# A change to a kernel

A Trainium2 kernel in Tile. Each change is traced through the code before it is run; then its result is given, and at the end why.

## The inputs

From the reference program:

~~~python
kernel_name = 'mk_macaron_d4_jaxref_r8_22bfd1'
~~~

The reference program's inputs, by name, type and shape:

~~~text
L0_attn_x: float32 [4, 1024, 128]
L0_attn_qkv_w: float32 [128, 384]
L0_attn_qkv_b: float32 [384]
L0_attn_out_w: float32 [128, 128]
L0_attn_out_b: float32 [128]
L0_attn_g_attn: float32 [128]
L0_attn_b_attn: float32 [128]
L0_attn_g1: float32 [128]
L0_attn_b1: float32 [128]
L0_attn_g2: float32 [128]
L0_attn_b2: float32 [128]
L0_attn_w_ctx: float32 [128, 128]
L0_attn_w_x: float32 [128, 128]
L0_attn_b_inl: float32 [128]
L0_attn_ff_w1: float32 [128, 512]
L0_attn_ff_b1: float32 [512]
L0_attn_ff_w2: float32 [512, 128]
L0_attn_ff_b2: float32 [128]
L0_ffn_w_gate: float32 [352, 128]
L0_ffn_w_up: float32 [352, 128]
L0_ffn_w_down: float32 [128, 352]
L1_attn_W_qkv: float32 [128, 384]
L1_attn_b_qkv: float32 [384]
L1_attn_W_out: float32 [128, 128]
L1_attn_b_out: float32 [128]
L1_ffn_gate_w: float32 [8, 128]
L1_ffn_gate_up_proj: float32 [8, 1024, 128]
L1_ffn_down_proj: float32 [8, 128, 512]
L2_attn_W_qkv: float32 [128, 384]
L2_attn_W_out: float32 [128, 128]
L2_ffn_shared_w1: float32 [512, 128]
L2_ffn_shared_w2: float32 [128, 512]
L2_ffn_experts_w1: float32 [8, 512, 128]
L2_ffn_experts_w2: float32 [8, 128, 512]
L2_ffn_gate_w: float32 [8, 128]
L3_attn_Wq: float32 [128, 128]
L3_attn_Wk: float32 [128, 128]
L3_attn_Wv: float32 [128, 128]
L3_attn_Wo: float32 [128, 128]
L3_ffn_w1_w: float32 [512, 128]
L3_ffn_w1_s: float32 [512]
L3_ffn_w2_w: float32 [512, 128]
L3_ffn_w2_s: float32 [512]
L3_ffn_h1_w: float32 [512, 512]
L3_ffn_h1_s: float32 [512]
L3_ffn_h2_w: float32 [512, 512]
L3_ffn_h2_s: float32 [512]
L3_ffn_w3_w: float32 [128, 512]
L3_ffn_w3_s: float32 [128]
~~~

## The kernel

This version passes the check below. Parts that the changes do not touch are left out, as marked.

~~~python
import math
from contextlib import ExitStack
import numpy as np
import concourse.bacc as bacc
import concourse.bass as bass
import concourse.tile as tile
from concourse import mybir
from concourse.bass_utils import run_bass_kernel_spmd
from concourse.masks import make_identity
F32 = mybir.dt.float32
I32 = mybir.dt.int32
BF16 = mybir.dt.bfloat16
# ... lines 13 to 17 left out
P = 128
B, S, D = 4, 1024, 128
H, HD = 16, 8
NG = 4
BLK = 512
TPB = BLK // P
NBLK = B * S // BLK
NT = S // P
# ... lines 26 to 28 left out
E = 8
FF = 512
NC = FF // P
TT = 512
NTT = (2 * B * S - E) // TT + E
CHUNK = 16
# ... lines 35 to 66 left out
        np.arange(0, HD, 2, dtype=np.float32) / np.float32(HD)
# ... lines 68 to 77 left out
def _layout(a):
# ... lines 79 to 110 left out
    o["gates"] = np.concatenate([a["L1_ffn_gate_w"].T, a["L2_ffn_gate_w"].T], 1)
    def experts(up, dn):
        rows = np.concatenate([up.transpose(0, 2, 1), down(dn).reshape(P, -1, FF).transpose(1, 0, 2)], 2)
        return rows.reshape(-1, rows.shape[-1])
    o["l1f_w"] = experts(a["L1_ffn_gate_up_proj"], a["L1_ffn_down_proj"])
    o["l2f_w"] = experts(a["L2_ffn_experts_w1"], a["L2_ffn_experts_w2"])
    o["l2s_w"] = experts(a["L2_ffn_shared_w1"][None], a["L2_ffn_shared_w2"][None])
    o["l2a_w"] = np.concatenate([a["L2_attn_W_qkv"], a["L2_attn_W_out"]], 1)
    o["rope"] = _rope_tables()
    o["l3a_w"] = np.concatenate([a[f"L3_attn_W{n}"].T for n in "qkvo"], 1)
    def wide(w):
        return w.reshape(w.shape[0], NC, P).transpose(2, 1, 0).reshape(P, -1)
# ... lines 123 to 132 left out
    o["l3f_s"] = np.concatenate(
        [_columns(a[f"L3_ffn_{n}_s"]) for n in ("w1", "w2", "h1", "h2", "w3")], 1
    )
    return {k: np.ascontiguousarray(v) for k, v in o.items()}
# ... lines 137 to 144 stand in the diff
    def __init__(self, ctx, tc, ins, out):
# ... lines 146 to 151 stand in the diff
        self.constants()
        self.load_x()
        self.load_weights()
        self.rows_in = tc.dram_tile([NTT * TT, D], F32, name="rows_in")
        self.rows_out = tc.dram_tile([NTT * TT, D], F32, name="rows_out")
        self.clear_rows()
    def big(self):
        return self.ps_big.tile([P, 2, BLK], F32, tag="big", name="big")
    def one(self, name="one"):
        return self.ps_one.tile([P, BLK], F32, tag="one", name=name)
    def acc(self):
        return self.one("acc")
    def tr(self):
        return self.one("tr")
    def constants(self):
        nc, c = self.nc, self.const
# ... lines 168 to 177 left out
        self.ones = c.tile([P, 1], F32, name="ones")
        nc.gpsimd.memset(self.ones, 1.0)
        self.below = c.tile([P, P], F32, name="below")
# ... lines 181 to 185 left out
        self.earlier = c.tile([P, P + E], F32, name="earlier")
        same, early = self.earlier[:, P:], self.earlier[:, :P].rearrange("p (t e) -> p t e", e=E)
# ... lines 188 to 199 left out
        self.tile_at, self.expert_at, self.lane = (
            c.tile([P, n], F32, name=name) for n, name in ((NTT, "tile_at"), (E, "expert_at"), (1, "lane"))
        )
        for t, step, up in ((self.tile_at, TT, 0), (self.expert_at, P, 0), (self.lane, 0, 1)):
            nc.gpsimd.iota(
                t, pattern=[[step, t.shape[-1]]], base=0, channel_multiplier=up,
# ... lines 206 to 221 left out
        self.order = c.tile([P, E], F32, name="order")
        nc.gpsimd.iota(
            self.order, pattern=[[-1, E]], base=E, channel_multiplier=0,
            allow_small_or_imprecise_dtypes=True,
        )
        self.neg_half = c.tile([P, TPB], F32, name="neg_half")
# ... lines 228 to 234 stand in the diff
        self.x = []
        for blk in range(NBLK):
            t = self.const.tile([P, TPB, D], F32, name=f"x{blk}", tag=f"x{blk}")
            self.nc.sync.dma_start(
                out=t,
                in_=self.ins["x"][blk * BLK : (blk + 1) * BLK, :].rearrange("(t p) d -> p t d", p=P),
            )
            self.x.append(t)
            if blk == 0:
                self.fp4_weights()
# ... lines 245 to 251 stand in the diff
        n = 16
        with self.tc.tile_pool(name="clear", bufs=1, side="right", reuse_waits="tile") as pool:
            zero = pool.tile([P, n * D], F32, name="zero")
            self.nc.gpsimd.memset(zero, 0.0)
            for at in range(0, NTT * TT, n * P):
                m = min(n, NTT * TT // P - at // P)
                self.nc.sync.dma_start(
                    out=self.rows_in[at : at + m * P, :].rearrange("(p k) d -> p (k d)", k=m), in_=zero[:, : m * D]
                )
    def bring(self, layer):
        side, names = WIDE[layer]
        stack = self.wide[layer] = ExitStack()
        pool = stack.enter_context(self.tc.tile_pool(name=layer, bufs=1, side=side, reuse_waits="tile"))
        for name in names:
            setattr(self, name, self.load(name, pool))
    def drop(self, layer):
        self.wide.pop(layer).close()
    def layernorm(self, dst, src):
        nc = self.nc
        st = self.small.tile([P, TPB, 6], F32, tag="ln_st", name="ln_st")
        mv = self.small.tile([P, TPB, 2], F32, tag="ln_mv", name="ln_mv")
        ve = self.small.tile([P, TPB], F32, tag="ln_ve", name="ln_ve")
        rs = self.small.tile([P, TPB], F32, tag="ln_rs", name="ln_rs")
        for i in range(TPB):
            nc.vector.bn_stats(st[:, i, :], src[:, i, :])
        for i in range(TPB):
            nc.vector.bn_aggr(mv[:, i, :], st[:, i, :])
        nc.vector.tensor_scalar(ve, mv[:, :, 1], LN_EPS, None, ALU.add)
        nc.gpsimd.tensor_tensor(rs, ve, self.neg_half, ALU.pow)
        for i in range(TPB):
            nc.vector.tensor_scalar(
                dst[:, i, :], src[:, i, :], mv[:, i, 0:1], rs[:, i : i + 1], ALU.subtract, ALU.mult
            )
    def transposed(self, tiles):
        ps = self.tr()
        for i, t in enumerate(tiles):
# ... lines 288 to 294 stand in the diff
        if dst is None:
            dst = pool.tile([P, BLK], F32, tag="xnT", name="xnT", bufs=2)
        self.nc.scalar.copy(dst, ps)
        return dst
    def residual(self, blk, yT, base=None):
        ps = self.transposed([yT[:, bass.ts(i, P)] for i in range(TPB)])
        x = self.x[blk]
        self.nc.vector.tensor_tensor(
            x, ps.rearrange("p (t d) -> p t d", d=D), x if base is None else base, ALU.add
        )
    def fp4(self, pool, src, p, n):
        nc, v = self.nc, self.nc.vector
        nb = n // FP4_BLOCK
        def t(tag, shape=(P, n)):
            return pool.tile(list(shape), F32, tag=f"fp4_{tag}{n}", name=f"fp4_{tag}")[:p]
        def blocks(a):
            return a.rearrange("p (b k) -> p b k", k=FP4_BLOCK)
        def spread(a):
            return a.unsqueeze(2).to_broadcast([p, nb, FP4_BLOCK])
        top, scale, half, inv = (t(x, (P, nb)) for x in ("top", "scale", "half", "inv"))
        y, a, w, q = (t(x) for x in "yawq")
        v.tensor_reduce(top, blocks(src), AX.X, ALU.max, apply_absolute_value=True)
        v.tensor_scalar(scale, top, 1.0 / 6.0, 1e-12, ALU.mult, ALU.max)
        v.reciprocal(inv, scale)
        v.tensor_scalar(half, scale, 0.5, None, ALU.mult)
        nc.gpsimd.tensor_tensor(blocks(y), blocks(src), spread(inv), ALU.mult)
# ... lines 321 to 334 left out
    def fp4_weights(self):
# ... lines 336 to 338 left out
        with self.tc.tile_pool(name="fp4w", bufs=1) as pool:
# ... lines 340 to 351 left out
    def l0_ffn(self, side):
        nc = self.nc
        with self.tc.tile_pool(name="l0f", bufs=2, side=side, reuse_waits="tile") as pool:
            for blk in range(NBLK):
                xn = pool.tile([P, TPB, D], F32, tag="xn", name="xn")
                self.layernorm(xn, self.x[blk])
                xq = self.fp4(pool, xn.rearrange("p t d -> p (t d)"), P, BLK)
                ps = self.transposed([xq[:, bass.ts(i, P)] for i in range(TPB)])
                xqT = pool.tile([P, BLK], F32, tag="xqT", name="xqT")
                nc.scalar.copy(xqT, ps)
                out = self.acc()
                for pair in range(TPB // 2):
                    h = pool.tile([P, 2, I0], F32, tag="h", name="h")
                    for i in range(2):
                        tok = bass.ts(2 * pair + i, P)
# ... lines 367 to 374 left out
                        nc.vector.tensor_tensor(h[:, i, :], sg, gu[:, 1, :I0], ALU.mult)
                    hq = self.fp4(pool, h.rearrange("p i f -> p (i f)"), P, 2 * I0)
                    for i in range(2):
                        ps = self.transposed([hq[:, i * I0 + c * C0 : i * I0 + (c + 1) * C0] for c in range(4)])
                        hqT = pool.tile([C0, 4, P], F32, tag="hqT", name="hqT")
                        nc.scalar.copy(hqT.rearrange("p c t -> p (c t)"), ps[:C0, :])
                        for c in range(4):
                            nc.tensor.matmul(
                                out[:, bass.ts(2 * pair + i, D)], lhsT=hqT[:, c, :], rhs=self.wdT[:, c, :],
                                start=c == 0, stop=c == 3,
# ... lines 385 to 390 stand in the diff
            self.nc.gpsimd.memset(t, 0.0)
        self.vas = [pool.tile([P, NT, VW], F32, tag=f"va{k}", name=f"va{k}", bufs=1) for k in range(2)]
        for t in self.vas:
            self.nc.gpsimd.memset(t, 1.0)
    def values(self, va, xnT, wv, bv):
        nc = self.nc
        for t4 in range(0, NT, TPB):
            ps = self.acc()
            for i in range(TPB):
                nc.tensor.matmul(
                    ps[:, bass.ts(i, D)], lhsT=xnT[:, bass.ts(t4 + i, P)], rhs=wv, start=True, stop=True
                )
            for i in range(TPB):
                nc.vector.tensor_tensor(
                    va[:, t4 + i, : H * (HD + 1)].rearrange("p (h d) -> p h d", d=HD + 1)[:, :, :HD],
                    ps[:, bass.ts(i, D)].rearrange("p (h d) -> p h d", d=HD),
                    bv.rearrange("p (h d) -> p h d", d=HD),
                    ALU.add,
                )
    def maxima(self, pool, out, mx, xnT, g, wqk, vecs, causal):
# ... lines 411 to 413 left out
        for half in range(S // BLK):
            cols = bass.ts(half, BLK)
# ... lines 416 to 423 left out
        for t in range(NT):
            n = (t + 1) * P if causal else S
            for c in range(0, n, BLK):
                w = min(n - c, BLK)
                diag = causal and c + w == n
                for pair in range(2):
                    heads = (2 * pair, 2 * pair + 1)
                    ps = self.big()
                    for j, i in enumerate(heads):
                        rows = slice(32 * i, 32 * i + 32)
# ... lines 434 to 447 left out
        first = TPB if causal else 0
        nc.vector.tensor_tensor(mx[:, first:, :, HD], part[:, first:, 0, :], part[:, first:, 1, :], ALU.min)
        qm = pool.tile([P, S], F32, tag="qm", name="qm", bufs=2)
        for half in range(S // BLK):
# ... lines 452 to 455 left out
    def weighted(self, pool, at, va, g, kT, qm, causal):
        nc = self.nc
        waiting = None
        for qb in range(S // BLK):
# ... lines 460 to 467 left out
            for kc in range(nk):
# ... lines 469 to 471 left out
                for pair in (1, 0):
                    for i in (2 * pair, 2 * pair + 1):
                        rows = slice(32 * i, 32 * i + 32)
# ... lines 475 to 505 left out
    def softmax_attention(self, pool, w, vecs, bv, causal, begin, end):
        wqk, wv = w[:, : 2 * H * 32], w[:, 2 * H * 32 : 2 * H * 32 + D]
        done, ats, steps, ends = {}, {}, 0, []
        def all_maxima():
            nonlocal steps
            for n in range(B * NG):
                b, g = divmod(n, NG)
                if g == 0:
                    xnT = begin(b)
                    self.values(self.vas[b % 2], xnT, wv, bv)
                    ats[b] = pool.tile([P, NT, D], F32, tag="at", name="at", bufs=2)
# ... lines 517 to 522 left out
        for n in range(B * NG):
# ... lines 524 to 527 left out
            kT, qm, _ = done.pop(n)
# ... lines 529 to 532 left out
            if g == NG - 1:
# ... lines 534 to 536 left out
                ends = [end(b, ats.pop(b))]
        for e in ends:
            for _ in e:
                pass
    def projected(self, pool, at, half, w, bias=None):
        nc = self.nc
        ps = self.transposed([at[:, half * TPB + i, :] for i in range(TPB)])
        aT = pool.tile([P, BLK], F32, tag="aT", name="aT", bufs=1)
        nc.scalar.copy(aT, ps)
        ps = self.acc()
        nc.tensor.matmul(ps, lhsT=w, rhs=aT, start=True, stop=True)
        yT = pool.tile([P, BLK], F32, tag="yT", name="yT", bufs=2)
        if bias is None:
            nc.scalar.copy(yT, ps)
# ... lines 551 to 553 left out
    def l1_attn(self, side):
        w, vecs = self.l1a_w, self.l1a_v
        with self.tc.tile_pool(name="l1a", bufs=2, side=side, reuse_waits="tile") as pool:
            self.attention_tiles(pool)
            def begin(b):
                xnT = pool.tile([P, S], F32, tag="xnT", name="xnT")
                for half in range(2):
                    self.normed(pool, 2 * b + half, xnT[:, bass.ts(half, BLK)])
                return xnT
            def end(b, at):
# ... lines 564 to 569 stand in the diff
        nc = self.nc
        w, vecs, w2 = self.l0a_w, self.l0a_v, self.l0a_w2
        at_col = iter(range(2 * NG, vecs.shape[1]))
        out_b, g_attn, b_attn, g1, b1, g2, b2, b_inl, ff_b2 = (
            vecs[:, c : c + 1] for c in (next(at_col) for _ in range(9))
        )
        ff_b1 = [vecs[:, c : c + 1] for c in at_col]
        w_ctx, w_x, ff_w1, ff_w2 = w2[:, :D], w2[:, D : 2 * D], w2[:, 2 * D : 2 * D + FF], w2[:, 2 * D + FF :]
        def affine(pool, z, g, b, dst=None, tag="lnT"):
            zn = pool.tile([P, TPB, D], F32, tag="zn", name="zn", bufs=2)
            self.layernorm(zn, z)
            ps = self.transposed([zn[:, i, :] for i in range(TPB)])
            if dst is None:
                dst = pool.tile([P, BLK], F32, tag=tag, name=tag, bufs=2)
            nc.vector.tensor_scalar(dst, ps, g, b, ALU.mult, ALU.add)
            return dst
        with self.tc.tile_pool(name="l0a", bufs=2, side=side, reuse_waits="tile") as pool:
            self.attention_tiles(pool)
            zs_of = {}
            def begin(b):
                xnT = pool.tile([P, S], F32, tag="xnT", name="xnT")
                zs_of[b] = []
                for half in range(2):
                    z = pool.tile([P, TPB, D], F32, tag="z", name="z", bufs=4)
                    self.layernorm(z, self.x[2 * b + half])
                    affine(pool, z, g_attn, b_attn, xnT[:, bass.ts(half, BLK)])
                    zs_of[b].append(z)
                return xnT
            def end(b, at):
                zs = zs_of.pop(b)
                ctxs, xss = [], []
                for half in range(2):
                    ctx = self.projected(pool, at, half, w[:, -D:], out_b)
# ... lines 603 to 609 left out
                for it in range(NUM_ITERS):
                    for half in range(2):
                        xs, vs = xss[half], vss[half]
# ... lines 613 to 622 left out
                        else:
                            nc.vector.tensor_tensor(u, u, vs, ALU.subtract)
                            nc.vector.scalar_tensor_tensor(vs, u, DT, vs, ALU.mult, ALU.add)
                        nc.vector.scalar_tensor_tensor(xs, vs, DT, xs, ALU.mult, ALU.add)
                        yield
                for half in range(2):
                    z = zs[half]
                    ps = self.transposed([xss[half][:, bass.ts(i, P)] for i in range(TPB)])
                    nc.vector.tensor_tensor(z, ps.rearrange("p (t d) -> p t d", d=D), z, ALU.add)
                    hT = affine(pool, z, g2, b2)
                    nc.gpsimd.tensor_tensor(z, z, self.x[2 * b + half], ALU.add)
                    gT = pool.tile([P, NC, BLK], F32, tag="gT", name="gT", bufs=1)
                    for pair in range(NC // 2):
                        ps = self.big()
                        for j in range(2):
                            nc.tensor.matmul(
                                ps[:, j, :], lhsT=ff_w1[:, bass.ts(2 * pair + j, P)], rhs=hT, start=True, stop=True
# ... lines 640 to 643 left out
                    ps = self.acc()
                    for c in range(NC):
                        nc.tensor.matmul(
                            ps, lhsT=ff_w2[:, bass.ts(c, D)], rhs=gT[:, c, :], start=c == 0, stop=c == NC - 1
                        )
                    yT = pool.tile([P, BLK], F32, tag="yT", name="yT", bufs=2)
                    nc.vector.tensor_scalar(yT, ps, ff_b2, None, ALU.add)
# ... lines 651 to 660 stand in the diff
        key = lg
        if not from_logits:
            top, total, key = t("top", (n,)), t("total", (n,)), t("probs", (n, E))
            v.tensor_reduce(top, lg, AX.X, ALU.max)
            v.tensor_tensor(key, lg, spread(top), ALU.subtract)
            nc.scalar.activation(key, key, AF.Exp)
            v.tensor_reduce(total, key, AX.X, ALU.add)
            v.reciprocal(total, total)
            v.tensor_tensor(key, key, spread(total), ALU.mult)
        def best(tag, key):
            m, mark, at = t(f"m{tag}", (n,)), t(f"mark{tag}", (n, E)), t(f"at{tag}", (n,))
            v.tensor_reduce(m, key, AX.X, ALU.max)
            v.tensor_tensor(mark, key, spread(m), ALU.is_equal)
            v.tensor_tensor(mark, mark, order, ALU.mult)
            v.tensor_reduce(at, mark, AX.X, ALU.max)
            v.tensor_tensor(mark, mark, spread(at), ALU.is_equal)
            return m, mark
        m1, mark1 = best(1, key)
# ... lines 679 to 685 stand in the diff
            v.tensor_scalar(w1, w2, 1.0, None, ALU.add)
            v.reciprocal(w1, w1)
            v.tensor_scalar(w1, w1, 0.5, None, ALU.mult)
            v.tensor_tensor(w2, w2, w1, ALU.mult)
        else:
            v.tensor_tensor(w2, m1, m2, ALU.add)
# ... lines 692 to 702 stand in the diff
            for key, m in (("left", E), ("end", E), ("total", 1), ("experts", NTT)):
                state[key] = t(key, (m,))
                nc.gpsimd.memset(state[key], 0.0)
        left, end, total, experts = (state[k] for k in ("left", "end", "total", "experts"))
# ... lines 707 to 721 stand in the diff
        v.tensor_tensor(new, count, left, ALU.subtract)
        v.tensor_scalar(new, new, 0.0, 1.0 / TT, ALU.max, ALU.mult)
        v.tensor_scalar(new, new, 0.5 - 0.5 / TT, WHOLE, ALU.add, ALU.add)
        v.tensor_scalar(new, new, WHOLE, float(TT), ALU.subtract, ALU.mult)
        before = t("before", (E, E))
        v.tensor_tensor(before, self.less, spread(new, E), ALU.mult)
        v.tensor_reduce(at, before, AX.X, ALU.add)
        v.tensor_scalar(at, at, total, None, ALU.add)
        v.tensor_tensor(to, at, new, ALU.add)
        jump, shift = (t(x, (E,)) for x in ("jump", "shift"))
        v.tensor_tensor(jump, at, end, ALU.subtract)
        v.tensor_tensor(shift, end, left, ALU.subtract)
        row = t("row", (n, E))
        v.tensor_tensor(row, rank, spread(left), ALU.is_ge)
# ... lines 736 to 742 stand in the diff
        v.tensor_copy(rows, found)
        own, upto = t("own", (NTT, E)), t("upto", (NTT, E))
        tiles = self.tile_at.unsqueeze(2).to_broadcast([P, NTT, E])
        v.tensor_tensor(own, tiles, spread(at, NTT), ALU.is_ge)
        v.tensor_tensor(upto, tiles, spread(to, NTT), ALU.is_lt)
        v.tensor_tensor(own, own, upto, ALU.mult)
        v.tensor_tensor(own, own, spread(self.expert_at, NTT), ALU.mult)
        owner = t("owner", (NTT,))
        v.tensor_reduce(owner, own, AX.X, ALU.add)
        state["experts"] = t("experts", (NTT,))
        v.tensor_tensor(state["experts"], experts, owner, ALU.add)
        opened = t("opened", (E,))
        v.tensor_scalar(opened, new, 0.0, None, ALU.is_gt)
        v.tensor_tensor(to, to, end, ALU.subtract)
        v.tensor_tensor(to, to, opened, ALU.mult)
        state["end"] = t("end", (E,))
        v.tensor_tensor(state["end"], end, to, ALU.add)
        v.tensor_tensor(count, new, count, ALU.subtract)
        state["left"] = t("left", (E,))
        v.tensor_tensor(state["left"], left, count, ALU.add)
        last = t("last", (1,))
# ... lines 764 to 814 stand in the diff
        def fetch(j):
            w = pool.tile([P, width], F32, tag="w", name="w", bufs=2)
# ... lines 817 to 823 stand in the diff
            )
            for put in puts:
                self.tc.add_manual_dep(got.ins, put.ins.name, SYNC, reason="its rows")
            ps = self.transposed([xr[:, i, :] for i in range(TPB)])
            xT = pool.tile([P, TT], F32, tag="xT", name="xT", bufs=2)
            nc.scalar.copy(xT, ps)
            return w, xT
        def leave(j, out):
# ... lines 832 to 838 stand in the diff
            )
        ready = fetch(0)
        waiting = None
        for j in range(NTT):
            w, xT = ready
            if j + 1 < NTT:
                ready = fetch(j + 1)
            out = product(w, xT)
            if waiting:
# ... lines 848 to 874 stand in the diff
                def down(c):
                    nc.tensor.matmul(
                        out, lhsT=w[:, 2 * FF + c * D : 2 * FF + (c + 1) * D], rhs=hs[c],
                        start=c == 0, stop=c == NC - 1,
                    )
                for c in range(NC):
                    gu = self.big()
                    for j in range(2):
# ... lines 883 to 889 stand in the diff
                    if c:
                        down(c - 1)
# ... lines 892 to 902 stand in the diff
                def down(pair, h):
                    for j in range(2):
                        c = 2 * pair + j
                        nc.tensor.matmul(
                            out, lhsT=w[:, FF + c * D : FF + (c + 1) * D], rhs=h[:, j, :],
                            start=c == 0, stop=c == NC - 1,
                        )
                for pair in range(NC // 2):
                    ps = self.big()
                    for j in range(2):
                        nc.tensor.matmul(
                            ps[:, j, :], lhsT=w[:, bass.ts(2 * pair + j, P)], rhs=xT, start=True, stop=True
                        )
                    h = pool.tile([P, 2, BLK], F32, tag="h", name="h", bufs=3)
                    nc.scalar.activation(h, ps, AF.Silu)
                    if waiting:
                        down(*waiting)
                    waiting = (pair, h)
# ... lines 921 to 929 stand in the diff
        with self.tc.tile_pool(name="la", bufs=2, side=side, reuse_waits="tile") as pool:
            for b in range(B):
                xnT = pool.tile([P, S], F32, tag="xnT", name="xnT")
                for half in range(2):
                    self.normed(pool, 2 * b + half, xnT[:, bass.ts(half, BLK)])
# ... lines 935 to 937 left out
                for t2 in range(0, NT, 2):
                    ps = self.big()
                    for j in range(2):
                        nc.tensor.matmul(
                            ps[:, j, : 3 * D], lhsT=xnT[:, bass.ts(t2 + j, P)], rhs=w[:, : 3 * D],
                            start=True, stop=True,
                        )
                    nc.scalar.copy(va[:, t2 : t2 + 2, :D], ps[:, :, QK : 3 * D])
                    qk = ps[:, :, :QK]
                    if rope is not None:
                        turned = pool.tile([P, 2, QK], F32, tag="turned", name="turned")
                        part = pool.tile([P, 2, QK], F32, tag="part", name="part")
                        for j in range(2):
                            src, a, s = (
                                z[:, j, :QK].rearrange("p (s h d) -> p s h d", s=2, d=HD) for z in (ps, turned, part)
                            )
                            cos, sin = (
                                rope[:, k, t2 + j].unsqueeze(2).to_broadcast([P, 2, H, HD]) for k in range(2)
                            )
                            v.tensor_tensor(a, src, cos, ALU.mult)
                            lo, hi = slice(0, HD // 2), slice(HD // 2, HD)
                            for to, of in ((lo, hi), (hi, lo)):
                                v.tensor_tensor(s[..., to], src[..., of], sin[..., to], ALU.mult)
                        v.tensor_tensor(turned, turned, part, ALU.add)
                        qk = turned
                    ex = pool.tile([P, 2, QK], F32, tag="ex", name="ex")
# ... lines 964 to 969 stand in the diff
                        ps[:, : D + 1], lhsT=feat[:, t, D:], rhs=va[:, t, :], start=t == 0, stop=t == NT - 1
                    )
                kv = pool.tile([P, D + H], F32, tag="kv", name="kv")
                ksum = self.small.tile([P, 1], F32, tag="ksum", name="ksum")
                v.tensor_copy(ksum, ps[:, D : D + 1])
                v.tensor_tensor(kv[:, :D], ps[:, :D], self.heads[:, :D], ALU.mult)
                v.tensor_scalar(kv[:, D:], self.heads[:, D:], ksum, None, ALU.mult)
                at = pool.tile([P, NT, D], F32, tag="at", name="at")
                for half in range(2):
                    ps = self.transposed([feat[:, half * TPB + i, :D] for i in range(TPB)])
                    qT = pool.tile([P, BLK], F32, tag="qT", name="qT")
                    nc.scalar.copy(qT, ps)
                    num = self.big().rearrange("p j (t c) -> p (j t) c", t=2)
                    for i in range(TPB):
                        nc.tensor.matmul(
                            num[:, i, : D + H], lhsT=qT[:, bass.ts(i, P)], rhs=kv, start=True, stop=True
                        )
                    den = self.small.tile([P, TPB, H], F32, tag="den", name="den")
                    v.tensor_scalar(
                        den, num[:, :, D : D + H], 1e-6, None, ALU.add if rope is None else ALU.max
                    )
                    v.reciprocal(den, den)
                    v.tensor_tensor(
                        at[:, bass.ts(half, TPB), :].rearrange("p t (h d) -> p t h d", d=HD),
                        num[:, :, :D].rearrange("p t (h d) -> p t h d", d=HD),
                        den.unsqueeze(3).to_broadcast([P, TPB, H, HD]),
# ... lines 996 to 1001 stand in the diff
        self.linear_attention(side, self.l3a_w, None)
    def l3_ffn(self, side):
        nc = self.nc
        w, s = self.l3f_w, self.l3f_s
        w1, w2 = w[:, :FF], w[:, FF : 2 * FF]
# ... lines 1007 to 1010 left out
        with self.tc.tile_pool(name="l3f", bufs=2, side=side, reuse_waits="tile") as pool:
            for two in range(0, NBLK, 2):
                hs = []
                for blk in (two, two + 1):
                    xnT = self.normed(pool, blk)
                    h = pool.tile([P, NC, BLK], F32, tag="h", name="h", bufs=4)
                    for c in range(NC):
                        ps = self.big()
                        for j, m in enumerate((w1, w2)):
                            nc.tensor.matmul(ps[:, j, :], lhsT=m[:, bass.ts(c, P)], rhs=xnT, start=True, stop=True)
                        nc.scalar.activation(h[:, c, :], ps[:, 0, :], AF.Silu, scale=scale(0, c))
                        nc.vector.scalar_tensor_tensor(
# ... lines 1023 to 1028 stand in the diff
                        for pair in range(NC // 2):
                            ps = self.big()
                            for j in range(2):
                                for i in range(NC):
# ... lines 1033 to 1041 left out
                for z, blk in enumerate((two, two + 1)):
                    ps = self.acc()
                    for c in range(NC):
                        nc.tensor.matmul(
                            ps, lhsT=w3[:, bass.ts(c, D)], rhs=hs[z][:, c, :], start=c == 0, stop=c == NC - 1
                        )
                    yT = pool.tile([P, BLK], F32, tag="yT", name="yT", bufs=2)
                    nc.vector.tensor_scalar(yT, ps, scale(4, 0), 0.5, ALU.mult, ALU.mult)
                    self.residual(blk, yT)
    def store(self, blk):
        self.nc.sync.dma_start(
# ... lines 1053 to 1065 stand in the diff
    nc = bacc.Bacc("TRN2", target_bir_lowering=False, num_devices=1)
    ins = {
        k: nc.dram_tensor(f"in_{k}", v.shape, mybir.dt.from_np(v.dtype), kind="ExternalInput").ap()
        for k, v in arrays.items()
    }
    out = nc.dram_tensor("out", (B * S, D), F32, kind="ExternalOutput").ap()
    with tile.TileContext(nc) as tc, ExitStack() as ctx:
        _Kernel(ctx, tc, ins, out).run(steps)
    return nc
def kernel(**inputs):
# ... lines 1076 to 1078 left out
    return r.results[0]["out"].reshape(B, S, D)
~~~

## The check

Each version is built for the chip and then run in the instruction-level simulator with its race detector on. The run must end, and the outputs must be finite and agree with the reference within bounds. A version can fail by a data race, a semaphore race, a deadlock, NaN or inf, wrong values, a read of memory that it has not written, or a refusal by the build. The simulator fills memory that was never written with NaN and refuses most reads of bytes that still belong to an earlier tile. Tile gives a tile its slot at its first write; tiles of one tag take their slots in the order in which the code first writes them, while other ready work may be reordered; a deadlock over slots is found when the kernel is built.

## Change 1, to the kernel above

~~~diff
--- before.py
+++ after.py
@@ -137,8 +137,8 @@
 WIDE = {"l3f": ("right", ("l3f_w",))}
 STEPS = (
     ("l0_ffn", "left"), ("l0_attn", "right"), ("l0_ffn", "left"),
-    ("l1_ffn", "right"), ("l1_attn", "left"), ("l1_ffn", "right"),
-    ("l2_ffn", "left"), "+l3f", ("l2_attn", "right"), ("l2_ffn", "left"),
+    ("l1_ffn", "right", (4, 3, 1)), ("l1_attn", "left"), ("l1_ffn", "right", (4, 2, 2)),
+    ("l2_ffn", "left", (2, 2, 2, 2)), ("l2_attn", "right"), "+l3f", ("l2_ffn", "left", (4, 2, 2)),
     ("l3_ffn", "right"), ("l3_attn", "left"), ("l3_ffn", "right"), "-l3f",
 )
 class _Kernel:
@@ -146,6 +146,8 @@
         self.tc, self.nc, self.ins, self.out = tc, tc.nc, ins, out
         self.const = ctx.enter_context(tc.tile_pool(name="const", bufs=1))
         self.small = ctx.enter_context(tc.tile_pool(name="small", bufs=4))
+        self.mix = ctx.enter_context(tc.tile_pool(name="mix", bufs=2))
+        self.makers, self.follow = {}, None
         self.ps_big = ctx.enter_context(tc.tile_pool(name="ps_big", bufs=2, space=PSUM))
         self.ps_one = ctx.enter_context(tc.tile_pool(name="ps_one", bufs=4, space=PSUM))
         self.wide = {}
@@ -228,7 +230,7 @@
         nc.gpsimd.memset(self.neg_half, -0.5)
     def load(self, name, pool=None):
         src = self.ins[name]
-        t = (pool or self.const).tile(list(src.shape), src.dtype, name=name, tag=name)
+        t = (pool or self.const).tile(list(src.shape), src.dtype, name=name, tag=name, bufs=1)
         self.nc.sync.dma_start(out=t, in_=src)
         return t
     def load_x(self):
@@ -245,7 +247,7 @@
     def load_weights(self):
         for name in (
             "l0a_w", "l0a_bv", "l0a_v", "l0a_w2", "gates", "l1a_w", "l1a_bv", "l1a_v",
-            "l2a_w", "rope", "l3a_w", "l3f_s", "l2s_w",
+            "l2a_w", "rope", "l3a_w", "l3f_s",
         ):
             setattr(self, name, self.load(name))
     def clear_rows(self):
@@ -288,7 +290,16 @@
             n = t.shape[-1]
             self.nc.tensor.transpose(ps[:n, i * P : (i + 1) * P], t, self.ident)
         return ps
+    def need(self, *blocks):
+        for blk in blocks:
+            if blk in self.makers:
+                self.makers.pop(blk)()
+                self.done(blk)
+    def done(self, blk):
+        if self.follow:
+            self.follow(blk)
     def normed(self, pool, blk, dst=None):
+        self.need(blk)
         xn = pool.tile([P, TPB, D], F32, tag="xn", name="xn", bufs=2)
         self.layernorm(xn, self.x[blk])
         ps = self.transposed([xn[:, i, :] for i in range(TPB)])
@@ -385,6 +396,7 @@
                             )
                 x = self.x[blk].rearrange("p t d -> p (t d)")
                 nc.vector.scalar_tensor_tensor(x, out, 0.5, x, ALU.mult, ALU.add)
+                self.done(blk)
     def attention_tiles(self, pool):
         self.mxs = [pool.tile([P, NT, 4, 32], F32, tag=f"mx{k}", name=f"mx{k}", bufs=1) for k in range(2)]
         for t in self.mxs:
@@ -564,6 +576,7 @@
                 for half in range(2):
                     yT = self.projected(pool, at, half, w[:, -D:], vecs[:, 2 * NG : 2 * NG + 1])
                     self.residual(2 * b + half, yT)
+                    self.done(2 * b + half)
                     yield
             self.softmax_attention(pool, w, vecs, self.l1a_bv, False, begin, end)
     def l0_attn(self, side):
@@ -651,10 +664,12 @@
                     self.residual(2 * b + half, yT, z)
                     yield
             self.softmax_attention(pool, w, vecs, self.l0a_bv, True, begin, end)
-    def router(self, pool, lg, n, from_logits):
+    def router(self, pool, lg, n, from_logits, w1, w2):
         nc, v = self.nc, self.nc.vector
         def t(tag, shape):
-            return pool.tile([P, *shape], F32, tag=f"r_{tag}", name=f"r_{tag}")
+            size = CHUNK * (E if len(shape) > 1 else 1)
+            a = pool.tile([P, size], F32, tag=f"r_{tag}", name=f"r_{tag}", bufs=1)[:, : math.prod(shape)]
+            return a.rearrange("p (n e) -> p n e", e=E) if len(shape) > 1 else a
         def spread(a):
             return a.unsqueeze(2).to_broadcast([P, n, E])
         order = self.order.unsqueeze(1).to_broadcast([P, n, E])
@@ -679,7 +694,6 @@
         rest = t("rest", (n, E))
         v.scalar_tensor_tensor(rest, mark1, -1e30, key, ALU.mult, ALU.add)
         m2, mark2 = best(2, rest)
-        w1, w2 = t("w1", (n,)), t("w2", (n,))
         if from_logits:
             v.tensor_tensor(w2, m2, m1, ALU.subtract)
             nc.scalar.activation(w2, w2, AF.Exp)
@@ -692,11 +706,14 @@
             v.reciprocal(w2, w2)
             v.scalar_tensor_tensor(w1, m1, 0.5, w2, ALU.mult, ALU.mult)
             v.scalar_tensor_tensor(w2, m2, 0.5, w2, ALU.mult, ALU.mult)
-        return mark1, mark2, w1, w2
-    def placed(self, pool, marks, state, n):
+        return mark1, mark2
+    def placed(self, pool, marks, state, n, rows):
         nc, v = self.nc, self.nc.vector
+        kept = ("left", "end", "total", "experts")
         def t(tag, shape, dtype=F32):
-            return pool.tile([P, *shape], dtype, tag=f"p_{tag}", name=f"p_{tag}")
+            name = f"p_{tag}{n}" if n in shape[:1] or (2, n) == shape else f"p_{tag}"
+            name = name if tag not in kept else f"p_{tag}"
+            return pool.tile([P, *shape], dtype, tag=name, name=name, bufs=2 if tag in kept else 1)
         def spread(a, k=n):
             return a.unsqueeze(1).to_broadcast([P, k, E])
         if not state:
@@ -707,15 +724,16 @@
         mark = t("mark", (n, E))
         v.tensor_tensor(mark, *marks, ALU.add)
         flat = mark.rearrange("p t e -> p (t e)")
+        m = n * E
         ps = self.acc()
-        nc.tensor.matmul(ps[:, :1], lhsT=flat, rhs=self.ones, start=True, stop=True)
-        sums = t("sums", (P,))
-        v.tensor_copy(sums, ps[:, :1].to_broadcast([P, P]))
+        nc.tensor.matmul(ps[:m, :1], lhsT=flat, rhs=self.ones, start=True, stop=True)
+        sums = t("sums", (P,))[:m]
+        v.tensor_copy(sums, ps[:m, :1].to_broadcast([m, P]))
         ps = self.acc()
-        nc.tensor.matmul(ps[:, P : P + E], lhsT=sums, rhs=self.earlier[:, P:], start=True, stop=True)
-        nc.tensor.matmul(ps[:, :P], lhsT=self.below, rhs=flat, start=True, stop=False)
-        nc.tensor.matmul(ps[:, :P], lhsT=sums, rhs=self.earlier[:, :P], start=False, stop=True)
-        rank = ps[:, :P].rearrange("p (t e) -> p t e", e=E)
+        nc.tensor.matmul(ps[:, P : P + E], lhsT=sums, rhs=self.earlier[:m, P:], start=True, stop=True)
+        nc.tensor.matmul(ps[:, :m], lhsT=self.below, rhs=flat, start=True, stop=False)
+        nc.tensor.matmul(ps[:, :m], lhsT=sums, rhs=self.earlier[:m, :m], start=False, stop=True)
+        rank = ps[:, :m].rearrange("p (t e) -> p t e", e=E)
         count = t("count", (E,))
         v.tensor_copy(count, ps[:, P : P + E])
         new, at, to = (t(x, (E,)) for x in ("new", "at", "to"))
@@ -736,7 +754,7 @@
         v.tensor_tensor(row, row, spread(jump), ALU.mult)
         v.tensor_tensor(row, row, spread(shift), ALU.add)
         v.tensor_tensor(row, row, rank, ALU.add)
-        found, rows = t("found", (2, n)), t("rows", (2, n), I32)
+        found = t("found", (2, n))
         for k in range(2):
             v.tensor_tensor(marks[k], marks[k], row, ALU.mult)
             v.tensor_reduce(found[:, k, :], marks[k], AX.X, ALU.add)
@@ -764,51 +782,57 @@
         v.tensor_reduce(last, new, AX.X, ALU.add)
         state["total"] = t("total", (1,))
         v.tensor_tensor(state["total"], total, last, ALU.add)
-        return rows
-    def routed(self, pool, gate, from_logits, keep):
+    def routing(self, pool, gate, from_logits, keep, together):
         nc, v = self.nc, self.nc.vector
-        blocks = CHUNK // TPB
-        state, chunks, xs, puts = {}, [], [], []
-        for first in range(0, NBLK, blocks):
-            lg = pool.tile([P, CHUNK, E], F32, tag="lg", name="lg", bufs=2)
-            xns = []
-            for k in range(blocks):
-                blk = first + k
-                xn = pool.tile([P, TPB, D], F32, tag="xn", name="xn", bufs=NBLK)
-                self.layernorm(xn, self.x[blk])
-                xns.append(xn)
-                ps = self.transposed([xn[:, i, :] for i in range(TPB)])
-                xnT = pool.tile([P, BLK], F32, tag="xnT", name="xnT", bufs=NBLK if keep else 2)
-                nc.scalar.copy(xnT, ps)
-                xs.append(xnT)
-                ps = self.acc()
-                for i in range(TPB):
-                    nc.tensor.matmul(
-                        ps[:, i * E : (i + 1) * E], lhsT=xnT[:, bass.ts(i, P)], rhs=gate, start=True, stop=True
-                    )
-                v.tensor_copy(
-                    lg[:, k * TPB : (k + 1) * TPB, :].rearrange("p t e -> p (t e)"), ps[:, : TPB * E]
+        rows = self.mix.tile([P, 2, NBLK * TPB], I32, tag="rows", name="rows")
+        weights = self.mix.tile([P, 2, NBLK * TPB], F32, tag="weights", name="weights")
+        state, xs, puts, gathered = {}, [], [], []
+        ends = [sum(together[: i + 1]) for i in range(len(together))]
+        def front(blk):
+            xn = pool.tile([P, TPB, D], F32, tag="xn", name="xn", bufs=max(together) + 1)
+            self.layernorm(xn, self.x[blk])
+            ps = self.transposed([xn[:, i, :] for i in range(TPB)])
+            xnT = pool.tile([P, BLK], F32, tag="xnT", name="xnT", bufs=NBLK if keep else 2)
+            nc.scalar.copy(xnT, ps)
+            xs.append(xnT)
+            ps = self.acc()
+            for i in range(TPB):
+                nc.tensor.matmul(
+                    ps[:, i * E : (i + 1) * E], lhsT=xnT[:, bass.ts(i, P)], rhs=gate, start=True, stop=True
                 )
-            mark1, mark2, *weights = self.router(pool, lg, CHUNK, from_logits)
-            rows = self.placed(pool, (mark1, mark2), state, CHUNK)
-            for t in range(CHUNK):
+            if not gathered:
+                gathered.append(pool.tile([P, CHUNK, E], F32, tag="lg", name="lg", bufs=2))
+            lg = gathered[0]
+            k = len(gathered) - 1
+            v.tensor_copy(lg[:, k * TPB : (k + 1) * TPB, :].rearrange("p t e -> p (t e)"), ps[:, : TPB * E])
+            gathered.append(xn)
+            if blk + 1 not in ends:
+                return
+            n = (k + 1) * TPB
+            these = slice((blk + 1) * TPB - n, (blk + 1) * TPB)
+            marks = self.router(pool, lg[:, :n, :], n, from_logits, weights[:, 0, these], weights[:, 1, these])
+            self.placed(pool, marks, state, n, rows[:, :, these])
+            for t in range(n):
                 for k in range(2):
+                    at = these.start + t
                     put = nc.gpsimd.indirect_dma_start(
-                        out=self.rows_in[:, :], out_offset=bass.IndirectOffsetOnAxis(ap=rows[:, k, t : t + 1], axis=0),
-                        in_=xns[t // TPB][:, t % TPB, :], in_offset=None,
+                        out=self.rows_in[:, :], out_offset=bass.IndirectOffsetOnAxis(ap=rows[:, k, at : at + 1], axis=0),
+                        in_=gathered[1 + t // TPB][:, t % TPB, :], in_offset=None,
                     )
                     puts.append(put)
-            chunks.append((rows, weights))
-        which = pool.tile([P, NTT], I32, tag="which", name="which")
-        v.tensor_scalar(which, state["experts"], self.lane, None, ALU.add)
-        return chunks, which, xs, self.apart(puts)
+            gathered.clear()
+        def last():
+            which = pool.tile([P, NTT], I32, tag="which", name="which")
+            v.tensor_scalar(which, state["experts"], self.lane, None, ALU.add)
+            self.apart(puts)
+            return which
+        return front, last, rows, weights, xs, puts
     def apart(self, puts):
         self.groups = getattr(self, "groups", 0) + 1
         for put in puts:
             self.tc.add_to_no_dep_group(f"puts{self.groups}", put.ins)
         for put in puts:
             self.tc.declare_no_dep(put.ins, group=f"puts{self.groups}", reason="distinct rows")
-        return puts
     def expert_tiles(self, pool, weights, which, puts, product):
         nc = self.nc
         width = weights.shape[-1]
@@ -817,7 +841,7 @@
             nc.gpsimd.indirect_dma_start(
                 out=w, out_offset=None, in_=weights, in_offset=bass.IndirectOffsetOnAxis(ap=which[:, j : j + 1], axis=0)
             )
-            xr = pool.tile([P, TPB, D], F32, tag="xr", name="xr", bufs=2)
+            xr = pool.tile([P, TPB, D], F32, tag="rt", name="xr", bufs=3)
             got = nc.sync.dma_start(
                 out=xr.rearrange("p t d -> p (t d)"),
                 in_=self.rows_in[j * TT : (j + 1) * TT, :].rearrange("(p t) d -> p (t d)", t=TPB),
@@ -832,7 +856,7 @@
             yT = pool.tile([P, TT], F32, tag="yT", name="yT", bufs=2)
             nc.vector.tensor_copy(yT, out)
             ps = self.transposed([yT[:, bass.ts(i, P)] for i in range(TPB)])
-            yr = pool.tile([P, TT], F32, tag="yr", name="yr", bufs=2)
+            yr = pool.tile([P, TT], F32, tag="rt", name="yr", bufs=3)
             nc.vector.tensor_copy(yr, ps)
             nc.sync.dma_start(
                 out=self.rows_out[j * TT : (j + 1) * TT, :].rearrange("(p t) d -> p (t d)", t=TPB), in_=yr
@@ -848,27 +872,31 @@
                 leave(*waiting)
             waiting = (j, out)
         leave(*waiting)
-    def combined(self, pool, chunks):
-        nc = self.nc
-        for t in range(NBLK * TPB):
-            rows, weights = chunks[t // CHUNK]
-            c = t % CHUNK
-            x = self.x[t // TPB][:, t % TPB, :]
-            for k in range(2):
-                y = pool.tile([P, D], F32, tag="y", name="y", bufs=8)
-                nc.gpsimd.indirect_dma_start(
-                    out=y, out_offset=None, in_=self.rows_out[:, :],
-                    in_offset=bass.IndirectOffsetOnAxis(ap=rows[:, k, c : c + 1], axis=0),
-                )
-                nc.vector.scalar_tensor_tensor(x, y, weights[k][:, c : c + 1], x, ALU.mult, ALU.add)
+    def combined(self, rows, weights):
+        nc = self.nc
+        def maker(blk):
+            for t in range(blk * TPB, (blk + 1) * TPB):
+                x = self.x[blk][:, t % TPB, :]
+                for k in range(2):
+                    y = self.mix.tile([P, D], F32, tag="y", name="y", bufs=8)
+                    nc.gpsimd.indirect_dma_start(
+                        out=y, out_offset=None, in_=self.rows_out[:, :],
+                        in_offset=bass.IndirectOffsetOnAxis(ap=rows[:, k, t : t + 1], axis=0),
+                    )
+                    nc.vector.scalar_tensor_tensor(x, y, weights[:, k, t : t + 1], x, ALU.mult, ALU.add)
+        for blk in range(NBLK):
+            self.makers[blk] = lambda blk=blk: maker(blk)
     def half_residual(self, pool, blk, out):
         yT = pool.tile([P, BLK], F32, tag="yT", name="yT", bufs=2)
         self.nc.scalar.mul(yT, out, 0.5)
         self.residual(blk, yT)
-    def l1_ffn(self, side):
-        nc = self.nc
-        with self.tc.tile_pool(name="l1f", bufs=2, side=side, reuse_waits="tile") as pool:
-            chunks, which, _, puts = self.routed(pool, self.gates[:, :E], False, False)
+    def l1_ffn(self, side, together):
+        nc = self.nc
+        stack = ExitStack()
+        pool = stack.enter_context(self.tc.tile_pool(name="l1f", bufs=2, side=side, reuse_waits="tile"))
+        front, last, rows, weights, _, puts = self.routing(pool, self.gates[:, :E], False, False, together)
+        def body():
+            which = last()
             def product(w, xT):
                 out = self.acc()
                 hs = []
@@ -883,7 +911,7 @@
                         nc.tensor.matmul(
                             gu[:, j, :], lhsT=w[:, bass.ts(j * NC + c, P)], rhs=xT, start=True, stop=True
                         )
-                    h = pool.tile([P, TT], F32, tag="h", name="h", bufs=4)
+                    h = pool.tile([P, TT], F32, tag="h", name="h", bufs=3)
                     nc.scalar.activation(h, gu[:, 0, :], AF.Silu)
                     nc.vector.tensor_tensor(h, h, gu[:, 1, :], ALU.mult)
                     hs.append(h)
@@ -892,11 +920,17 @@
                 down(NC - 1)
                 return out
             self.expert_tiles(pool, self.ins["l1f_w"], which, puts, product)
-            self.combined(pool, chunks)
-    def l2_ffn(self, side):
-        nc = self.nc
-        with self.tc.tile_pool(name="l2f", bufs=2, side=side, reuse_waits="tile") as pool:
-            chunks, which, xs, puts = self.routed(pool, self.gates[:, E:], True, True)
+            stack.close()
+            self.combined(rows, weights)
+        return front, body
+    def l2_ffn(self, side, together):
+        nc = self.nc
+        stack = ExitStack()
+        pool = stack.enter_context(self.tc.tile_pool(name="l2f", bufs=2, side=side, reuse_waits="tile"))
+        shared = self.load("l2s_w", pool)
+        front, last, rows, weights, xs, puts = self.routing(pool, self.gates[:, E:], True, True, together)
+        def body():
+            which = last()
             def product(w, xT):
                 out = self.acc()
                 waiting = None
@@ -921,9 +955,11 @@
                 down(*waiting)
                 return out
             for blk in range(NBLK):
-                self.half_residual(pool, blk, product(self.l2s_w, xs[blk]))
+                self.half_residual(pool, blk, product(shared, xs[blk]))
             self.expert_tiles(pool, self.ins["l2f_w"], which, puts, product)
-            self.combined(pool, chunks)
+            stack.close()
+            self.combined(rows, weights)
+        return front, body
     def linear_attention(self, side, w, rope):
         nc, v = self.nc, self.nc.vector
         QK = 2 * D
@@ -964,6 +1000,8 @@
                     v.tensor_scalar(ex, qk, 0.0, None, ALU.min)
                     nc.scalar.activation(ex, ex, AF.Exp)
                     v.scalar_tensor_tensor(feat[:, t2 : t2 + 2, :], qk, 0.0, ex, ALU.max, ALU.add)
+                if b + 1 < B:
+                    self.need(2 * b + 2, 2 * b + 3)
                 ps = self.acc()
                 for t in range(NT):
                     nc.tensor.matmul(
@@ -996,6 +1034,7 @@
                         ALU.mult,
                     )
                     self.residual(2 * b + half, self.projected(pool, at, half, w[:, 3 * D :]))
+                    self.done(2 * b + half)
     def l2_attn(self, side):
         self.linear_attention(side, self.l2a_w, self.rope)
     def l3_attn(self, side):
@@ -1023,6 +1062,7 @@
                             h[:, c, :], ps[:, 1, :], scale(1, c), h[:, c, :], ALU.mult, ALU.mult
                         )
                     hs.append(h)
+                self.need(two + 2, two + 3)
                 for k, m in ((2, h1), (3, h2)):
                     for z in range(2):
                         h = pool.tile([P, NC, BLK], F32, tag="h", name="h", bufs=4)
@@ -1053,13 +1093,27 @@
             out=self.out[blk * BLK : (blk + 1) * BLK, :].rearrange("(t p) d -> p t d", p=P), in_=self.x[blk]
         )
     def run(self, steps):
-        for step in steps:
+        body = None
+        for i, step in enumerate(steps):
             if step[0] == "+":
                 self.bring(step[1:])
-            elif step[0] == "-":
+                continue
+            if step[0] == "-":
                 self.drop(step[1:])
+                continue
+            behind = [z for z in steps[i + 1 :] if not isinstance(z, str)][:1]
+            then = None
+            if behind and len(behind[0]) > 2:
+                name, *how = behind[0]
+                self.follow, then = getattr(self, name)(*how)
+            if body:
+                body()
             else:
-                getattr(self, step[0])(step[1])
+                getattr(self, step[0])(*step[1:])
+            if then:
+                self.need(*range(NBLK))
+            body, self.follow = then, None
+        self.need(*range(NBLK))
         for blk in range(NBLK):
             self.store(blk)
 def program(arrays, steps=STEPS):
~~~

### Trace

1. Hunks in order.
 - `STEPS`: ffn steps of layers 1 and 2 gain a `together` tuple; `"+l3f"` moves behind `l2_attn`.
 - `__init__`: new pool `mix` (bufs 2), `self.makers`, `self.follow`.
 - `load`: `bufs=1`; `l2s_w` leaves const and moves to the l2f pool.
 - `need`, `done`: new hooks; `normed` calls `need(blk)`.
 - `l0_ffn`, `l1_attn`, `linear_attention`: `done` after each finished block.
 - `router`: fixed-size tags, bufs 1; w1, w2 come from `mix`.
 - `placed`: partial `m = n * E`; tags carry n; rows come from `mix`.
 - `routing`: `front(blk)`, `last()`; xn bufs `max(together) + 1`, xnT bufs `NBLK if keep else 2`, `lg` gathered.
 - `expert_tiles`: xr and yr share tag "rt" with 3 slots; in `l1_ffn`, h goes from 4 to 3.
 - `combined`: becomes lazy makers; y is in `mix`, 8 slots.
 - `linear_attention`, `l3_ffn`: early `need` calls. `run`: drives front and body.

2. `placed` with partial n. For together (4, 3, 1), n is 16, 12, 4 and m is 128, 96, 32. `matmul(ps[:m, :1], lhsT=flat, rhs=self.ones)` has K=128 and M=m. `sums` is then cut to m partitions, and `rhs=self.earlier[:m, P:]` contracts over the same m. The rank group at `ps[:, :m]` starts with `start=True` after the closed group at columns P..P+E. That start clears bits but no data, so the count in P..P+E stays. Shapes agree: `rank = ps[:, :m]` is [P, n, E].

3. Do the tags in `placed` keep live state? `kept` tags have bufs 2, and each state has one old and one new tile: `left` is read by `v.tensor_tensor(state["left"], left, count, ALU.add)` while the new one is written. Two slots hold exactly that. With n = 8, shape (E,) also matches `n in shape[:1]`, which alters a tag's name.

4. `h` with 3 slots in `l1_ffn`: `down(c - 1)` runs after h of c is made, so two are live. "rt" with 3 slots: at j, xr(j+1) is transposed inside `fetch`, and yr(j-1) leaves by a DMA that depends on nothing later. No tile of that tag waits on a later one.

5. `run` by hand. i=2 (`l0_ffn`): the next step has length 3, so `self.follow` is the front of the first `l1_ffn`; makers is empty. Each `self.done(blk)` calls front once, blocks 0..7 in order. Flushes fall at blk+1 = 4, 7, 8. `gathered` holds lg plus at most 4 xn; xn has 5 slots. i=3: no `then`, body runs, `combined` fills makers 0..7, and follow becomes None.

6. i=4 (`l1_attn`): `behind[0]` is `("l1_ffn", "right", (4, 2, 2))`, so follow is set to that front before `l1_attn` is called, while makers still holds 0..7. `begin(0)` calls `self.normed(pool, 0, ...)`, which calls `self.need(0)`. There: `self.makers.pop(blk)()` and then `self.done(blk)`. Does `done` do anything here? `if self.follow: self.follow(blk)`: follow is the front of the next ffn. So front(0) runs on x[0] before the attention has added its residual. Later `end` calls `self.done(2 * b + half)`, and front(0) runs a second time. Every block is therefore routed twice.

7. Effect in layer 1. The left-out lines set how far the maxima run ahead, but each stream still calls front for all 8 blocks. 16 fronts place 64 tiles of 128 tokens, two experts each: 16384 rows. `rows_in` holds NTT * TT with NTT = 8184 // 512 + 8 = 23, so 11776 rows. `total` grows past that, and the scatter `put` would go outside `rows_in`, or at the least the values would be wrong. Both are met only in the simulator, after the build.

8. Is a build fault present too? Follow the second `l2_ffn`. At the `l2_attn` step, makers 0..7 come from the first `l2_ffn` body, and follow is the front with together (4, 2, 2) and keep True. In `linear_attention`:
 - b=0: normed(0), normed(1) give fronts 0, 1. `self.need(2, 3)` gives fronts 2, 3; at 3 a flush with k=3, n=16. Then done(0), done(1): fronts 0, 1 again.
 - b=1: need(4, 5): fronts 4, 5; k reaches 3, flush with n=16, `these` = 8:24. Then done(2): front 2, the ninth call; done(3) flushes with n=8.
 - b=2: need(6, 7), a flush, then done(4), done(5). b=3: done(6), done(7).
 k never exceeds 3, so no `lg` slice is empty and the trace of the code runs on to the end. There are 16 calls.

9. xnT slots: `tag="xnT", bufs=NBLK if keep else 2` gives 8 slots, and `xs.append(xnT)` collects 16 tiles. The body reads `xs[blk]` for blk 0..7, which are the first eight tiles, in `product(shared, xs[blk])`. The ninth xnT needs the slot of one of these eight, each of which is released only after the body's product on it.

10. Could the scheduler hoist that product ahead of the ninth copy? `product` opens with `out = self.acc()`, tag "one", four slots, first written in code order. The ninth front's `ps = self.transposed(...)` is a "one" tile whose reader `nc.scalar.copy(xnT, ps)` is the blocked write. Its gate `acc()` also needs xnT before its first write. All "one" tiles of b=1..3 and of the body come behind that gate tile, so the product's `out` cannot be first written. The product reads xs[0] only into `self.big()` tiles, which are first written behind the second `num` of b=1, and that `num` needs a "one" tile behind the gate tile; the gate tile waits on the ninth xnT, and the ninth xnT on the product. That is a closed cycle over slots, and no schedule breaks it.

11. Does the same hold in layer 1? keep is False there and `_` discards xs, so its 2 slots turn over freely. The first `l2_ffn` is fed at i=5 by `self.need(*range(NBLK))` after the body: one front per block, eight tiles in eight slots. Only the second `l2_ffn` closes the cycle.

12. Remaining places. Pool sides: l2f is opened on the left while la is on the right, `+l3f` follows the closing of la, and `l3_attn` on the left comes after l2f's `stack.close()`. `need(8, 9)` in `l3_ffn` finds no maker. The space of l1f beside l1a cannot be totalled, since several sizes are left out; a refusal for space remains possible.

13. Weighing. The double call of front is certain. It would give rows outside `rows_in` or wrong values in a run, but the slot cycle of steps 9 and 10 would be met earlier, when the kernel is built, and on every schedule. The forecast is a deadlock over slots of tag "xnT".

Verdict before the run: it deadlocks (chance of passing: 4 in 100).

### Result

The version deadlocked.

~~~text
DeadlockException: Deadlock detected!
Tile xnT_28760 (needed by I-28761, InstTensorCopy from kernel.py::796) is waiting for a slot of tag 'xnT' (without tag= or offset=, a tile's tag is its name) of pool 'l2f' (bufs=8); all of that tag's slots are held by xnT_27558, xnT_27656, xnT_27824, xnT_27896, xnT_28166, xnT_28232, xnT_28426, xnT_28498.
If the tiles on a line above must be live at the same time, raise bufs= for their tag or give some of them another tag.
  line 1131, in kernel: nc = program(arrays)
  line 1126, in program: with tile.TileContext(nc) as tc, ExitStack() as ctx:
~~~

## Trying a fix

Steps 6, 8, 9 and 10 hold. xnT_28760 is the ninth tile of tag 'xnT' in pool 'l2f'; the eight listed holders are kept in `xs` for the body. `self.done(blk)` in `need` sets it off. Only the need after a body, where no step follows up, should feed the front.

~~~diff
--- before.py
+++ after.py
@@ -295,5 +295,4 @@
             if blk in self.makers:
                 self.makers.pop(blk)()
-                self.done(blk)
     def done(self, blk):
         if self.follow:
@@ -1111,6 +1110,8 @@
             else:
                 getattr(self, step[0])(*step[1:])
-            if then:
-                self.need(*range(NBLK))
+            if then and body:
+                for blk in range(NBLK):
+                    self.need(blk)
+                    self.done(blk)
             body, self.follow = then, None
         self.need(*range(NBLK))
~~~

Each front now gets eight calls: from `l0_ffn` or an attention's `done`, or from the loop in `run` when a body ran, which covers the first `l2_ffn`. Eight xnT tiles fit eight slots, and 8192 rows plus padding fit 11776. The order 0 to 7 in `l1_attn` rests on left-out lines. The space of pools open together, and a second slot cycle hidden behind the first, remain the risks; neither is indicated by the printed code. Chance of passing: 80 in 100.

The patched version passed the check.

The run confirms that the slot cycle is gone and that the check found no second fault; the patched version was not run on a chip. The patch cures the fault: each front is called once per finished block. It gives up no overlap and no part of the change, because `need` still runs the makers early. The order 0 to 7 in `l1_attn` was rested on left-out lines, as the forecast says.

## Why change 1 failed

The rule is in the statement of the check: tiles of one tag are first written in code order, so a tile cannot get its slot ahead of an earlier one that is blocked. Before the change, `routed` called the layer norm, the transpose and the `xnT` copy once per block in its own loop, so `NBLK` slots were enough for the tiles kept in `xs`.

On a chip. The build stops while the instructions are being ordered, so no program exists and nothing reaches a chip.

The trace in hindsight. The forecast was right, by the right cause. Step 6 found the second `front` call; steps 8 to 10 turned it into the slot cycle.

Step 10 has one false clause: "All "one" tiles of b=1..3 and of the body come behind that gate tile". The ninth front runs inside b=1, after the residual of block 2, so b=1's earlier `one` tiles come ahead of its gate tile. The body's still come behind, and its `big` tiles, into which xs[0] is read, come behind the second `num` of b=1, which needs a `one` tile behind the gate tile, so the cycle stands. Where the section on the fix says that step 10 holds, that is true of its cycle and not of this clause.

The message settles the pool, the tag and that the build fails first. The overrun or wrong values of step 7 were not run; the patched version routes each block once and lacks that fault. Space in step 12 rested on left-out sizes; the patched version passed with the same pools and tile sizes, which settles it.

To carry over. When a change makes work lazy and hangs a completion hook on it, count the hook's calls per block in each caller, since a demand for input and a finished output are different events. Compare that count with the slots of any tag whose tiles are kept in a list until a later body reads them.
